# A change to a kernel

A Trainium2 kernel in raw Bass. Each change is traced through the code before it is run; then its result is given, and at the end why.

## The inputs

From the reference program:

~~~python
kernel_name = 'mk_dlrm_tower_d1_rec_r8_01dc1e'
~~~

The reference program's inputs, by name, type and shape:

~~~text
dense_ctx: float32 [1024, 16]
ids: int32 [1024, 32]
tbl_0: float32 [125000, 16]
tbl_1: float32 [1250, 16]
tbl_2: float32 [1000, 16]
tbl_3: float32 [125000, 16]
tbl_4: float32 [125000, 16]
tbl_5: float32 [1250, 16]
tbl_6: float32 [12500, 16]
tbl_7: float32 [1250, 16]
tbl_8: float32 [1000, 16]
tbl_9: float32 [1000, 16]
tbl_10: float32 [1250, 16]
tbl_11: float32 [125000, 16]
tbl_12: float32 [1250, 16]
tbl_13: float32 [12500, 16]
tbl_14: float32 [1250, 16]
tbl_15: float32 [1250, 16]
tbl_16: float32 [1000, 16]
tbl_17: float32 [1000, 16]
tbl_18: float32 [12500, 16]
tbl_19: float32 [125000, 16]
tbl_20: float32 [125000, 16]
tbl_21: float32 [1250, 16]
tbl_22: float32 [125000, 16]
tbl_23: float32 [125000, 16]
tbl_24: float32 [12500, 16]
tbl_25: float32 [125000, 16]
tbl_26: float32 [125000, 16]
tbl_27: float32 [125000, 16]
tbl_28: float32 [12500, 16]
tbl_29: float32 [125000, 16]
tbl_30: float32 [12500, 16]
tbl_31: float32 [1000, 16]
W_top1: float32 [272, 512]
b_top1: float32 [512]
W_top2: float32 [512, 256]
b_top2: float32 [256]
W_top3: float32 [256, 1]
L0_rec_W0: float32 [128, 1024]
L0_rec_b0: float32 [128]
L0_rec_W1: float32 [128, 2048]
L0_rec_b1: float32 [128]
L0_rec_W2: float32 [128, 2048]
L0_rec_b2: float32 [128]
~~~

## The kernel

This version passes the check below. Parts that the changes do not touch are left out, as marked.

~~~python
from contextlib import ExitStack
import concourse.bass as bass
from concourse import mybir
ALU = mybir.AluOpType
AXIS = mybir.AxisListType
ACT = mybir.ActivationFunctionType
F32 = mybir.dt.float32
F32R = mybir.dt.float32r
I32 = mybir.dt.int32
U32 = mybir.dt.uint32
P = 128
FIELDS = 32
EMBED = 16
HALF = 64
QUAD = 4
COLS = QUAD * P
TILES_PER_BLOCK = EMBED // QUAD
ITEM = 2
GROUP = 4
CHUNKS = FIELDS * HALF // P
GROUPS = CHUNKS // GROUP
ITEMS = CHUNKS // ITEM
XROWS = FIELDS + FIELDS // 2
DENSE = 16
COPY = 32
RUN = 8
WRAP = FIELDS - 2
BYTES = 4
TOP1, TOP2 = 512, 256
def number(t):
    return TILES_PER_BLOCK * t[0] + t[1]
def after(t, n):
    return (t[0], t[1] + n)
def uses_of_parity(t):
    return TILES_PER_BLOCK // 2 * t[0] + t[1] // 2 + 1
TAIL = (0, -1)
SLOT = [(1, 0), (1, 1), (2, 0), (1, 2), (2, 1), (1, 3), (0, 0), (2, 2), TAIL, (1, 4), (0, 1),
        (2, 3), (1, 5), (2, 4), (1, 6), (2, 5), (1, 7), (2, 6), (2, 7)]
EARLY = {-1: [TAIL, (0, 0), (0, 1)],
         0: [(1, 0), (1, 1), (1, 2), (1, 3), (1, 4), (0, 0), TAIL, (1, 5), (0, 1), (1, 6), (1, 7)]}
START = 2
WHOLE, BY_POOL, BY_DVE = range(3)
SPLIT = (BY_POOL, BY_DVE)
RING = (4, 4, 2)
WHOLE2 = (2, 6)
LAST_BY_DVE = [(2, 2), (2, 5), (2, 7)]
ADD_KEPT_AFTER = (1, 1)
KEPT = 4
FOLD_KEPT_AFTER = (2, 2)
LOOKUPS_AFTER = ((0, 0, 2, 0, 1, 2, 3), (0, 0, 1, 1, 1, 2, 2))
LOOKUPS_FIRST = (0, 1)
def kind_of(item, last):
    if item[0] < 2 or item == WHOLE2:
        return WHOLE
    return BY_DVE if last and item in LAST_BY_DVE else BY_POOL
FIRST_UNITS = {(2, 1): (1, 0, 0), (2, 3): (1, 0, 1), (2, 5): (1, 0, 2), (2, 7): (1, 0, 3)}
UNITS = [(1, 0, 0), (1, 0, 1), (1, 0, 2), (1, 0, 3), (2, 0, 0), (1, 1, 0), (1, 1, 1), (1, 1, 2), (1, 1, 3),
         (2, 0, 1), (2, 1, 0), (3, 0, 0), (2, 1, 1), (3, 1, 0)]
def units_to(unit, layers=(1, 2, 3)):
    return len([u for u in UNITS[:UNITS.index(unit) + 1] if u[0] in layers])
def slot_items(n, tiles):
    tile = {0: n + 1, 1: n, 2: n - 1}
    return [x for x in EARLY.get(n, SLOT) if 0 <= tile[x[0]] < tiles]
def of_kind(items, kind, last=False):
    return [x for x in items if x != TAIL and kind_of(x, last) == kind]
class Plan:
    def __init__(self, tiles):
        self.tiles = tiles
        self.steady = [len(of_kind(SLOT, kind)) for kind in (WHOLE, *SPLIT)]
        assert all(TILES_PER_BLOCK * n % ring == 0 for n, ring in zip(self.steady, RING))
    def items(self, s):
        return slot_items(number(s), self.tiles) if isinstance(s[0], int) else SLOT
    def is_last(self, s):
        return isinstance(s[0], int) and number(s) == self.tiles
    def kind(self, s, item):
        return kind_of(item, self.is_last(s))
    def before(self, kind, n):
        return sum(len(of_kind(slot_items(m, self.tiles), kind)) for m in range(-1, n))
    def rank(self, s, item):
        return of_kind(self.items(s), self.kind(s, item), self.is_last(s)).index(item)
    def entry(self, s, item):
        kind = self.kind(s, item)
        if isinstance(s[0], int):
            return self.before(kind, number(s)) + self.rank(s, item)
        return TILES_PER_BLOCK * self.steady[kind] * s[0] + self.before(kind, s[1]) + self.rank(s, item)
    def place(self, s, item, ring):
        kind = self.kind(s, item)
        if isinstance(s[0], int):
            return self.entry(s, item) % ring[kind]
        return (self.before(kind, s[1]) + self.rank(s, item)) % ring[kind]
def dlrm_tower(nc, dense_ctx, ids, tables, w_top1, b_top1, w_top2, b_top2, w_top3,
               w0, b0, w1, b1, w2, b2, xcols, out):
    batch = ids.shape[0]
    BLOCKS = batch // P
    TILES = BLOCKS * TILES_PER_BLOCK
    assert len(tables) == FIELDS
    plan = Plan(TILES)
    LAST0, LAST1, LAST2 = (0, GROUP // ITEM - 1), (1, ITEMS - 1), (2, ITEMS - 1)
    with ExitStack() as ctx:
        def sb(name, shape, dt=F32):
            return ctx.enter_context(nc.sbuf_tensor(name, shape, dt))
        def sb_at(name, shape, dt=F32):
            size = BYTES
            for n in shape[1:]:
                size *= n
            tensor = sb(name, shape, dt)
            return tensor, nc.sbuf_base - size
        def over(name, shape, dt, address):
            return nc.alloc_sbuf_tensor_at(name, shape, dt, offset=address)
        def ps(name, shape):
            return ctx.enter_context(nc.psum_tensor(name, shape, F32))
        def sem(name):
            return ctx.enter_context(nc.semaphore(name))
        w0T = sb("w0T", [P, GROUP, P])
        w0T_tail = sb("w0T_tail", [P, P], F32R)
        w1T = sb("w1T", [P, CHUNKS, P])
        w2T_high = sb("w2T_high", [P, CHUNKS, P], F32R)
        w2T_low = sb("w2T_low", [P, CHUNKS, P], F32R)
        w2T_whole = sb("w2T_whole", [P, ITEM, P])
        wt3 = sb("wt3", [P, TOP2 // P])
        dense_parts = sb("dense_parts", [P, batch], F32R)
        wt_dense_parts = sb("wt_dense_parts", [P, TOP1], F32R)
        ident = sb("ident", [P, P])
        bias0 = sb("bias0", [P, 1])
        bias1 = sb("bias1", [P, 1])
        bias_kept = sb("bias_kept", [P, 1])
        bias_last = sb("bias_last", [P, 1])
        neg_last = sb("neg_last", [P, 1])
        last_tiles = sb("last_tiles", [P, 1])
        bt1 = sb("bt1", [P, TOP1 // P])
        bt2 = sb("bt2", [P, TOP2 // P])
        ids_sb = sb("ids_sb", [P, BLOCKS, FIELDS], I32)
        ids_now = sb("ids_now", [P, FIELDS], I32)
        emb, emb_at = sb_at("emb", [P, FIELDS, EMBED])
# ... lines 135 to 139 left out
        spread, spread_at = zip(*[sb_at(f"spread{p}", [P, CHUNKS, COLS]) for p in range(2)])
# ... lines 141 to 144 left out
        high = [None] + [[sb(f"high{kind}{r}", [P, ITEM, COLS], F32R) for r in range(RING[kind])]
                         for kind in SPLIT]
        unsplit, low = [None], [None]
        for kind in SPLIT:
# ... lines 149 to 162 left out
        WT = [P, 2 * TOP1]
        wt1 = over("wt1", WT, F32, shifted_at)
        wt1_low = over("wt1_low", WT, F32R, shifted_at)
        wt1_high = over("wt1_high", WT, F32R, shifted_at + 2 * TOP1 * BYTES)
        wt2 = over("wt2", WT, F32, emb_at)
        wt2_low = over("wt2_low", WT, F32R, emb_at)
        wt2_high = over("wt2_high", WT, F32R, four_times_at)
        hidden1 = over("hidden1", [P, 2 * TOP1 // P, TOP1], F32, spread_at[0])
        hidden1_low = over("hidden1_low", [P, 2 * TOP1 // P, TOP1], F32R, spread_at[0])
        hidden1_high = over("hidden1_high", [P, 2 * TOP1 // P, TOP1], F32R, spread_at[0] + 2 * TOP1 // P * TOP1 * BYTES)
        y0 = ps("y0", [P, COLS])
        y1 = ps("y1", [P, COLS])
        y2 = [ps(f"y2_{p}", [P, COLS]) for p in range(2)]
        h0 = [ps(f"h0_{p}", [P, COLS]) for p in range(2)]
        h1 = ps("h1", [P, COLS])
        xT = ps("xT", [P, COLS])
        prep = [bank[:, :].rearrange("p (a b) -> p a b", b=P) for bank in y2]
        s_ids = sem("s_ids")
        s_w0 = sem("s_w0")
        s_w1 = sem("s_w1")
        s_w2 = sem("s_w2")
        s_ordered = sem("s_ordered")
        s_dense = sem("s_dense")
        s_biases = sem("s_biases")
        s_wt1 = sem("s_wt1")
        s_wt2 = sem("s_wt2")
# ... lines 189 to 208 left out
        s_xrows = sem("s_xrows")
        s_xcols = sem("s_xcols")
        s_unwrapped = sem("s_unwrapped")
        s_rotated = sem("s_rotated")
        s_first = sem("s_first")
        s_first_rows = sem("s_first_rows")
        s_shifted = sem("s_shifted")
        s_shifted_tail = sem("s_shifted_tail")
        s_spread = [[sem(f"s_spread{p}{g}") for g in range(GROUPS)] for p in range(2)]
        s_made = [sem(f"s_made{kind}") for kind in (WHOLE, *SPLIT)]
        s_high = [None] + [sem(f"s_high{kind}") for kind in SPLIT]
        s_low = [None] + [sem(f"s_low{kind}") for kind in SPLIT]
        s_used = [sem(f"s_used{kind}") for kind in (WHOLE, *SPLIT)]
        s_tail = sem("s_tail")
        s_tail_high = sem("s_tail_high")
        s_tail_low = sem("s_tail_low")
        s_tail_used = sem("s_tail_used")
        s_h0 = sem("s_h0")
        s_h1 = sem("s_h1")
        s_kept0 = sem("s_kept0")
        s_kept1 = sem("s_kept1")
        s_sum_kept = sem("s_sum_kept")
        s_sum2 = sem("s_sum2")
        s_z = sem("s_z")
        s_top_high = sem("s_top_high")
# ... lines 234 to 238 left out
        s_out = sem("s_out")
        flat = lambda ap: ap.rearrange("p a b -> p (a b)")
        w1_raw = flat(spread[0][:, 0:6, :])
        w2_raw = flat(spread[0][:, 6:12, :])
        w0_raw = flat(spread[0][:, 12:14, :])
        w0_wide = flat(spread[1][:, 9:13, :])
        w0_dist = flat(spread[0][:, 14:16, :])
        w_turned = [flat(prod[r][:, :, :]) for r in range(4)]
        dense_wide = flat(spread[1][:, 0:2, :]).rearrange("p (n c) -> p n c", c=P)
        wt_dense = spread[1][:, 2, :]
        unwrapped = flat(spread[1][:, 3:4, :])[:, 0:QUAD * XROWS]
        rotated = [spread[1][:, 4 + c, :] for c in range(GROUP + 1)]
        first_shifted = [y1, y2[0], y2[1], h1, h0[1]]
        FIRST_ORDER = [GROUP, 0, 1, 2, 3]
        y_rows = [acc_kept, acc_last]
        unit_bank = {(1, 0, 0): y0, (1, 0, 1): y1, (1, 0, 2): h0[0], (1, 0, 3): h0[1],
                     (1, 1, 0): y1, (1, 1, 1): h0[0], (1, 1, 2): h0[1], (1, 1, 3): h1,
                     (2, 0, 0): xT, (2, 0, 1): y0, (2, 1, 0): xT, (2, 1, 1): y0,
                     (3, 0, 0): y2[0], (3, 1, 0): y2[1]}
        PREP_GROUPS = 2 + 2 * GROUPS
        block = ctx.enter_context(nc.Block())
        @block.sync
        def _(sp):
            sp.dma_start(ids_sb[:, :, :], ids.rearrange("(n p) f -> p n f", p=P)).then_inc(s_ids, 16)
            sp.dma_start(w0_raw, w0[:, :]).then_inc(s_w0, 16)
            ALL, MORE = FIELDS * HALF, (CHUNKS + WRAP - FIELDS) * HALF
            for to, of in ((slice(0, ALL), slice(0, ALL)), (slice(ALL, ALL + MORE), slice(0, MORE))):
                sp.dma_start(w1_raw[0:HALF, to], w1[HALF:P, of]).then_inc(s_w1, 16)
                sp.dma_start(w1_raw[HALF:P, to], w1[0:HALF, of]).then_inc(s_w1, 16)
            for to, of in ((slice(0, ALL), slice(0, ALL)), (slice(ALL, ALL + MORE), slice(0, MORE))):
                sp.dma_start(w2_raw[:, to], w2[:, of]).then_inc(s_w2, 16)
            for to, of in ((bias0[HALF:P, :], b0[HALF:P]), (bias1[0:HALF, :], b1[HALF:P]),
                           (bias_kept[0:HALF, :], b0[0:HALF]), (bias_kept[HALF:P, :], b1[0:HALF]),
                           (bias_last[:, :], b2)):
                sp.dma_start(to, of.rearrange("(p a) -> p a", a=1)).then_inc(s_biases, 16)
            def load_shifted(t):
                sp.wait_ge(s_xrows, number(t) + 1)
# ... lines 276 to 288 left out
            def load_spread(t, g):
                x = xcols[number(t)]
                k = t[1]
                if not (isinstance(t[0], int) and number(t) < 2):
                    item = (2, GROUP // ITEM * (g + 1) - 1)
                    sp.wait_ge(s_made[plan.kind(after(t, -1), item)], plan.entry(after(t, -1), item) + 1)
                sp.dma_start(spread[k % 2][:, GROUP * g:GROUP * (g + 1), :],
                             bass.AP(x.tensor, x.offset + GROUP * g * COLS,
                                     [[2 * COLS, P // RUN], [0, RUN], [1, GROUP * COLS]])
                             ).then_inc(s_spread[k % 2][g], 16)
            def load_factors(t):
                load_shifted(t)
                if not isinstance(t[0], int) or number(t) >= 1:
                    load_spread(after(t, -1), GROUPS - 1)
                for g in range(GROUPS - 1):
                    load_spread(t, g)
# ... lines 305 to 322 left out
            load_spread((BLOCKS - 1, START + 1), GROUPS - 1)
            sp.wait_ge(s_made[WHOLE], plan.entry((BLOCKS - 1, TILES_PER_BLOCK - 2), LAST0) + 1)
            sp.dma_start(wt1[:, :].rearrange("p (c n) -> p c n", n=TOP1),
                         w_top1[0:2 * P, :].rearrange("(c p) n -> p c n", p=P)).then_inc(s_wt1, 16)
# ... lines 327 to 335 left out
        def _(pool):
# ... lines 337 to 342 left out
            def next_ids(b):
                pool.tensor_copy(ids_now[:, :], ids_sb[:, bass.ds(b, 1), :]).then_inc(s_now, 1)
                pool.wait_ge(s_now, b + 1)
                pool.sem_inc(s_block, 1)
            def begin(b):
                pool.wait_ge(s_looked, 16 * FIELDS * b)
                pool.wait_ge(s_emb, b)
                next_ids(b)
            def look_up(f):
                pool.indirect_dma_start(
                    out=looked_up[:, f, :], out_offset=None, in_=tables[f][:, :],
                    in_offset=bass.IndirectOffsetOnAxis(ap=ids_now[:, f:f + 1].bitcast(U32), axis=0),
                ).then_inc(s_looked, 16)
            def split_low(s, item):
                e, kind = plan.entry(s, item), BY_POOL
                pool.wait_ge(s_high[kind], e + 1)
                r = plan.place(s, item, RING)
                pool.tensor_tensor(low[kind][r][:, :, :], unsplit[kind][r][:, :, :],
                                   high[kind][r][:, :, :].bitcast(F32), ALU.subtract).then_inc(s_low[kind], 1)
            def split_tail(s):
                pool.wait_ge(s_tail_high, number(s) + 2)
                pool.wait_ge(s_tail_used, number(s) + 1)
                pool.tensor_tensor(tail_parts[:, :], tail[:, :], tail_high[:, :].bitcast(F32),
                                   ALU.subtract).then_inc(s_tail_low, 1)
            def slot(s):
                quarter = (s[1] + 2) % TILES_PER_BLOCK
                b = s[0] + (s[1] + 2) // TILES_PER_BLOCK + 1
                left = list(range(FIELDS // TILES_PER_BLOCK)) if not isinstance(b, int) or b < BLOCKS else []
                items = plan.items(s)
                mine = of_kind(items, BY_POOL, plan.is_last(s))
                def look_up_some(count):
                    for _ in range(count):
                        if left:
                            look_up(FIELDS // TILES_PER_BLOCK * quarter + left.pop(0))
                if TAIL in items and not mine:
                    split_tail(s)
                if mine:
                    look_up_some(LOOKUPS_FIRST[quarter > 0])
                for n, item in enumerate(mine):
                    split_low(s, item)
                    if TAIL in items and item == (2, 2):
                        split_tail(s)
                    if item == (2, 2) and left and quarter == 0:
                        begin(b)
                    look_up_some(LOOKUPS_AFTER[quarter > 0][n])
                for f in left:
                    look_up(FIELDS // TILES_PER_BLOCK * quarter + f)
# ... lines 390 to 403 left out
        def _(pe):
            def turn(n, chunks, rows, source):
                if n >= 2:
                    pe.wait_ge(s_stored, n - 1)
                for c in range(chunks):
                    last = pe.transpose(prep[n % 2][0:rows, c, :], source(c), ident[:, :])
                last.then_inc(s_turned, 1)
            pe.wait_ge(s_ident, 1)
            pe.wait_ge(s_sym, 10)
# ... lines 413 to 419 left out
            for b in range(BLOCKS):
                last = pe.transpose((y0, y1)[b // GROUP][:, P * (b % GROUP):P * (b % GROUP + 1)], dense_wide[:, b, :],
                                    ident[:, :])
            last.then_inc(s_denseT, 1)
            def turn_x(t):
                pe.wait_ge(s_four, number(t) + 1)
                if not (isinstance(t[0], int) and number(t) == 0):
                    pe.wait_ge(s_xrows, number(t))
                    pe.wait_ge(s_made[WHOLE], plan.entry(after(t, -2), LAST0) + 1)
                for e in range(QUAD):
                    last = pe.transpose(xT[:, P * e:P * (e + 1)],
                                        four_times[:, e, :, :].rearrange("p a f -> p (a f)"), ident[:, :])
                last.then_inc(s_xT, 1)
            def accumulator(s, layer):
                return y2[(s[1] - 1) % 2] if layer == 2 else (y0, y1)[layer]
            def begin_layer(s, layer):
                if layer == 0:
                    pe.wait_ge(s_kept0, number(s) + 1)
                elif layer == 1:
                    pe.wait_ge(s_kept1, number(s))
                elif not isinstance(s[0], int) or number(s) >= 2:
                    pe.wait_ge(s_sum2, number(s) - 2 + 1)
            def multiply(s, item):
                layer, n = item
                y = accumulator(s, layer)
                if n == 0:
                    begin_layer(s, layer)
                e, kind = plan.entry(s, item), plan.kind(s, item)
                if kind == WHOLE:
                    z = prod[plan.place(s, item, RING)]
                    pe.wait_ge(s_made[kind], e + 1)
                    for c in range(ITEM):
                        w = w2T_whole[:, c, :] if layer == 2 else (w0T, w1T)[layer][:, ITEM * n + c, :]
                        last = pe.matmul(y[:, :], w, z[:, c, :], start=(n == 0 and c == 0),
                                         stop=(item in (LAST0, LAST1) and c == ITEM - 1))
                    last.then_inc(s_used[kind], 1)
                else:
                    z = high[kind][plan.place(s, item, RING)]
                    pe.wait_ge(s_high[kind], e + 1)
                    for c in range(ITEM):
                        for w in (w2T_high, w2T_low):
                            pe.matmul(y[:, :], w[:, ITEM * n + c, :], z[:, c, :],
                                      start=(n == 0 and c == 0 and w is w2T_high), stop=False)
            def multiply_low(s, item):
                layer, n = item
                if item == TAIL:
                    pe.wait_ge(s_tail_low, number(s) + 2)
                    pe.matmul(y0[:, :], w0T_tail[:, :], tail_parts[:, :], start=False, stop=False).then_inc(s_tail_used, 1)
                    return
                kind = plan.kind(s, item)
                z = low[kind][plan.place(s, item, RING)]
                pe.wait_ge(s_low[kind], plan.entry(s, item) + 1)
                for c in range(ITEM):
                    last = pe.matmul(accumulator(s, layer)[:, :], w2T_high[:, ITEM * n + c, :],
                                     z[:, c, :], start=False, stop=(item == LAST2 and c == ITEM - 1))
                last.then_inc(s_used[kind], 1)
            def slot(s, between={}):
                items = plan.items(s)
                nxt = after(s, 2)
                turn_after = (2, 4) if (2, 4) in items else items[-1]
                waiting = None
                for item in items:
                    if item != TAIL:
                        multiply(s, item)
                    if waiting:
                        multiply_low(s, waiting)
                    waiting = item if item == TAIL or plan.kind(s, item) != WHOLE else None
                    if item in between:
                        first_unit(between[item])
                    if item == turn_after and (not isinstance(s[0], int) or number(nxt) < TILES):
                        if waiting and item == items[-1]:
                            multiply_low(s, waiting)
                            waiting = None
                        turn_x(nxt)
                if waiting:
                    multiply_low(s, waiting)
            turn_x((0, 0))
            pe.wait_ge(s_dense_parts, 1)
            for n, c in enumerate(FIRST_ORDER):
                pe.wait_ge(s_rotated, n + 1)
                for e in range(QUAD):
                    last = pe.transpose(first_shifted[c][:, P * e:P * (e + 1)], rotated[c][:, P * e:P * (e + 1)], ident[:, :])
                last.then_inc(s_first, 1)
            for k in range(-1, START):
                slot((0, k))
# ... lines 505 to 507 left out
            def three_passes(y, w_high, w_low, z_high, z_low, start=False, stop=False):
                pe.matmul(y, w_high, z_high, start=start, stop=False)
                pe.matmul(y, w_low, z_high, start=False, stop=False)
                return pe.matmul(y, w_high, z_low, start=False, stop=stop)
            def top1(unit, col):
                _, n, m = unit
                rows = slice(TOP1 * n, TOP1 * (n + 1))
                cols = slice(TOP1 * col + P * m, TOP1 * col + P * (m + 1))
                return three_passes(unit_bank[unit][:, :], wt1_high[:, cols], wt1_low[:, cols],
                                    z_high[n][col][:, :], z_low[col][:, rows], stop=(col == 1))
            def top1_dense(unit):
                _, n, m = unit
                pe.matmul(unit_bank[unit][:, :], wt_dense_parts[:, P * m:P * (m + 1)],
                          dense_parts[:, TOP1 * n:TOP1 * (n + 1)], start=True, stop=False)
            def top2(unit):
# ... lines 523 to 527 left out
                for c in range(TOP1 // P):
                    cols = slice(TOP2 * c + P * m, TOP2 * c + P * (m + 1))
                    of = TOP1 // P * n + c
                    last = three_passes(unit_bank[unit][:, :], wt2_high[:, cols], wt2_low[:, cols],
                                        hidden1_high[:, of, :], hidden1_low[:, of, :],
                                        start=(c == 0), stop=(c == TOP1 // P - 1))
                last.then_inc(s_top, 1)
            def top3(unit):
                _, n, _ = unit
                pe.wait_ge(s_relu, units_to((2, n, 1), (1, 2)))
                pe.wait_ge(s_sum2, TILES - 1 + n + 1)
                for c in range(TOP2 // P):
                    last = pe.matmul(unit_bank[unit][0:1, :], wt3[:, c:c + 1], prod[2 * n + c][:, 0, :],
                                     start=(c == 0), stop=(c == TOP2 // P - 1))
                last.then_inc(s_top, 1)
            def first_unit(unit):
                if unit == (1, 0, 0):
                    pe.wait_ge(s_top_high, 3)
                    pe.wait_ge(s_top_low, 3)
                    pe.wait_ge(s_kept1, TILES)
                top1_dense(unit)
                top1(unit, 0)
                top1(unit, 1).then_inc(s_top, 1)
# ... lines 551 to 553 left out
            second = [u for u in UNITS if u[:2] == (1, 1)]
            pe.wait_ge(s_made[plan.kind((BLOCKS - 1, TILES_PER_BLOCK), LAST2)],
                       plan.entry((BLOCKS - 1, TILES_PER_BLOCK), LAST2) + 1)
            pe.wait_ge(s_top_high, 5)
# ... lines 558 to 574 left out
        def _(act):
            TOP_HIGH_AFTER = {(TILES - 1, (2, 2)): (0, 1), (TILES - 1, (2, 3)): (2,), (TILES - 1, (2, 4)): (3,),
                              (TILES, (2, 4)): (4,)}
            RELU_AFTER = {(TILES, (2, 3)): (1, 0, 0), (TILES, (2, 5)): (1, 0, 1), (TILES, (2, 7)): (1, 0, 2)}
            for r, (raw, s_w, landed) in enumerate(((w1_raw, s_w1, 64), (w1_raw, s_w1, 64), (w2_raw, s_w2, 32), (w2_raw, s_w2, 32))):
                act.wait_ge(s_w, landed)
                for half in range(2):
                    first = (2 * GROUP * (r % 2) + CHUNKS * half) * HALF
                    last = act.copy(w_turned[r].rearrange("p (c h i j) -> p h c i j", h=2, i=HALF // RUN, j=RUN)[:, half],
                                    bass.AP(raw.tensor, raw.offset + first,
                                            [list(raw.ap[0]), [HALF, 2 * GROUP], [2 * HALF + RUN, HALF // RUN], [1, RUN]]))
                last.then_inc(s_ordered, 1)
            act.wait_ge(s_biases, 5 * 16)
            act.wait_ge(s_zero, 1)
# ... lines 589 to 591 left out
            act.wait_ge(s_dense, 16 * 2 * P // COPY)
            act.copy(wt_dense_parts[:, :], wt_dense).then_inc(s_dense_high, 1)
            def take_rows(t):
                b = t[0] + t[1] // TILES_PER_BLOCK
                act.wait_ge(s_looked, 16 * FIELDS * (b + 1))
                act.copy(emb[:, :, :], looked_up[:, :, :]).then_inc(s_emb, 1)
            def repeat_fields(t):
                q = t[1] % TILES_PER_BLOCK
                act.wait_ge(s_emb, t[0] + t[1] // TILES_PER_BLOCK + 1)
                act.wait_ge(s_xT, number(t))
                act.copy(four_times[:, :, :, :],
                         emb[:, :, QUAD * q:QUAD * (q + 1)].rearrange("p f e -> p e f").unsqueeze(2).to_broadcast(
                             [P, QUAD, GROUP, FIELDS])).then_inc(s_four, 1)
            def take_x(t):
                act.wait_ge(s_xT, number(t) + 1)
                act.wait_ge(s_xcols, 16 * number(t))
                act.copy(xrows[:, :], xT[0:XROWS, :]).then_inc(s_xrows, 1)
            def go_on(h, y, half, bias, s_h):
                lanes = slice(half * HALF, half * HALF + HALF)
                for to in (slice(0, HALF), slice(HALF, P)):
                    last = act.activation(h[to, :], y[lanes, :], ACT.Relu, bias=bias[lanes, :])
                last.then_inc(s_h, 1)
            def keep(t, y, half, s_kept):
                lanes = slice(half * HALF, half * HALF + HALF)
                act.activation(kept[t[1] % KEPT][lanes, :], y[lanes, :], ACT.Relu,
                               bias=bias_kept[lanes, :]).then_inc(s_kept, 1)
            def split_high(s, item):
                e, kind = plan.entry(s, item), plan.kind(s, item)
                act.wait_ge(s_made[kind], e + 1)
                r = plan.place(s, item, RING)
                act.copy(high[kind][r][:, :, :], unsplit[kind][r][:, :, :]).then_inc(s_high[kind], 1)
            def next_h0(s):
                act.wait_ge(s_used[WHOLE], plan.entry(s, LAST0) + 1)
                go_on(h0[(s[1] + 1) % 2], y0, 1, bias0, s_h0)
                if not isinstance(s[0], int) or number(s) >= 2:
                    act.wait_ge(s_sum_kept, number(s) - 1)
                keep(after(s, 1), y0, 0, s_kept0)
            def slot(s):
                items = plan.items(s)
                nxt = after(s, 2)
                more = not isinstance(s[0], int) or number(nxt) < TILES
                ready_after = (2, 2) if (2, 2) in items else (0, 0)
                h0_after = (2, 4) if (2, 4) in items else None
                x_after = (2, 5) if (2, 5) in items else None
                for item in items:
                    if item == TAIL:
                        act.wait_ge(s_tail, number(s) + 2)
                        act.wait_ge(s_tail_low, number(s) + 1)
                        act.copy(tail[0:HALF, :].bitcast(F32R), tail[0:HALF, :])
                        act.copy(tail_high[HALF:P, :], tail[HALF:P, :]).then_inc(s_tail_high, 1)
                    elif plan.kind(s, item) != WHOLE:
                        split_high(s, item)
                    if isinstance(s[0], int) and (number(s), item) in TOP_HIGH_AFTER:
                        for part in TOP_HIGH_AFTER[number(s), item]:
                            top_high(part)
                    if isinstance(s[0], int) and (number(s), item) in RELU_AFTER:
                        if item == (2, 3):
                            act.wait_ge(s_top_b, 3 * 16)
                        relu(RELU_AFTER[number(s), item])
                    if more and item == x_after:
                        take_x(nxt)
                    if item == h0_after and LAST0 in items:
                        next_h0(s)
                    if more and item == ready_after:
                        if nxt[1] % TILES_PER_BLOCK == 0:
                            take_rows(nxt)
                        repeat_fields(nxt)
                if h0_after is None and LAST0 in items:
                    next_h0(s)
                if more and x_after is None:
                    take_x(nxt)
                if LAST1 in items:
                    act.wait_ge(s_used[WHOLE], plan.entry(s, LAST1) + 1)
                    if LAST2 in items:
                        act.wait_ge(s_made[plan.kind(s, LAST2)], plan.entry(s, LAST2) + 1)
                    go_on(h1, y1, 0, bias1, s_h1)
                    keep(s, y1, 1, s_kept1)
            def top_high(part):
                n, col = part // 4, part % 4 % 2
                if part in (0, 1, 4):
# ... lines 672 to 682 left out
                else:
                    act.wait_ge(s_z, 2 * BLOCKS + col)
                    copy = act.copy(z_high[1][col][:, :], (z_kept, z_last)[col][:, TOP1:2 * TOP1])
                copy.then_inc(s_top_high, 1)
            def relu(unit):
                layer, n, m = unit
                act.wait_ge(s_top, units_to(unit))
                bank = unit_bank[unit][:, :]
                if layer == 1:
                    of = TOP1 // P * n + m
                    act.activation(hidden1[:, of, :], bank, ACT.Relu, bias=bt1[:, m:m + 1])
                    act.activation(hidden1_high[:, of, :], bank, ACT.Relu, bias=bt1[:, m:m + 1]).then_inc(s_relu, 1)
                else:
                    act.activation(prod[2 * n + m][:, 0, :], bank, ACT.Relu, bias=bt2[:, m:m + 1]).then_inc(s_relu, 1)
# ... lines 697 to 699 left out
            for n, c in enumerate(FIRST_ORDER):
                act.wait_ge(s_first, n + 1)
                act.copy(shifted_tail[:, :] if c == GROUP else shifted[:, c, :], first_shifted[c][:, :]).then_inc(
                    s_first_rows, 1)
            for k in range(-1, START):
# ... lines 705 to 716 left out
        def _(dve):
# ... lines 718 to 726 left out
            def diagonal(ap, width, start, count):
                return bass.AP(ap.tensor, ap.offset + start, [list(ap.ap[0]), [width + 1, count]])
            H = FIELDS // 2
# ... lines 730 to 745 left out
            homes += [w2T_high[:, GROUP * g:GROUP * (g + 1), :] for g in range(GROUPS)]
            lows = {2 + GROUPS + g: w2T_low[:, GROUP * g:GROUP * (g + 1), :] for g in range(GROUPS)}
            for n, home in enumerate(homes):
                dve.wait_ge(s_turned, n + 1)
                source = prep[1][:, 0, :] if n == 1 else prep[n % 2]
                if n == 1:
                    dve.tensor_copy(home, source).then_inc(s_tail_w, 1)
                    dve.wait_ge(s_tail_w, 1)
                    for quarter in (1, 3):
                        lanes = slice(FIELDS * quarter, FIELDS * (quarter + 1))
                        last = dve.tensor_tensor(w0T_tail[lanes, :], source[lanes, :],
                                                 w0T_tail[lanes, :].bitcast(F32), ALU.subtract)
                    last.then_inc(s_stored, 1)
                elif n in lows:
                    if WHOLE2[1] // (GROUP // ITEM) == n - 2 - GROUPS:
                        of = ITEM * WHOLE2[1] % GROUP
                        dve.tensor_copy(w2T_whole[:, :, :], source[:, of:of + ITEM, :])
                    dve.tensor_copy(home, source).then_inc(s_w_high, 1)
                    dve.wait_ge(s_w_high, sorted(lows).index(n) + 1)
                    dve.tensor_tensor(lows[n], source, home.bitcast(F32), ALU.subtract).then_inc(s_stored, 1)
                else:
                    dve.tensor_copy(home, source).then_inc(s_stored, 1)
            dve.wait_ge(s_biases, 5 * 16)
            dve.tensor_scalar(neg_last[:, :], bias_last[:, :], -1.0, None, ALU.mult).then_inc(s_neg, 1)
            dve.tensor_scalar(last_tiles[:, :], bias_last[:, :], float(TILES_PER_BLOCK), None, ALU.mult).then_inc(s_neg, 1)
            dve.wait_ge(s_neg, 2)
            dve.wait_ge(s_stored, PREP_GROUPS)
            dve.wait_ge(s_dense_high, 1)
            for lanes in (slice(COPY, 2 * COPY), slice(3 * COPY, P)):
# ... lines 775 to 778 left out
            dve.tensor_tensor(wt_dense_parts[HALF:P, :], wt_dense[HALF:P, :], wt_dense_parts[HALF:P, :].bitcast(F32),
                              ALU.subtract).then_inc(s_dense_parts, 1)
            dve.sem_inc(s_sum2, 1)
            dve.sem_inc(s_z, 1)
# ... lines 783 to 793 left out
            def multiply(s, item):
                layer, n = item
                t = after(s, {0: 1, 1: 0, 2: -1}[layer])
                if isinstance(s[0], int) and number(s) == -1:
                    dve.wait_ge(s_first_rows, {TAIL: 1, (0, 0): 3, (0, 1): 5}[item])
                elif item == (0, 0):
                    dve.wait_ge(s_shifted, 16 * GROUP * number(t))
                if item == (0, 0):
                    dve.wait_ge(s_xT, number(t) + 1)
                if item == TAIL:
                    if not isinstance(t[0], int) or number(t) > 0:
                        dve.wait_ge(s_shifted_tail, 16 * GROUP * number(t))
                    dve.wait_ge(s_tail_low, number(t))
                    dve.tensor_tensor(tail[:, :], shifted_tail[:, :], xT[:, :], ALU.mult).then_inc(s_tail, 1)
                    return
                x = shifted if layer == 0 else spread[t[1] % 2]
                b = (xT, h0[t[1] % 2], h1)[layer]
                if layer == 1:
                    if n == 0:
                        dve.wait_ge(s_h0, number(t) + 1)
                    if n % (GROUP // ITEM) == 0:
                        dve.wait_ge(s_spread[t[1] % 2][n // (GROUP // ITEM)], 16 * uses_of_parity(t))
                if item == (2, 0):
                    dve.wait_ge(s_h1, number(t) + 1)
                e, kind = plan.entry(s, item), plan.kind(s, item)
                if not isinstance(e, int) or e >= RING[kind]:
                    dve.wait_ge(s_used[kind], e - RING[kind] + 1)
                r = plan.place(s, item, RING)
                z = prod[r][:, :, :] if kind == WHOLE else unsplit[kind][r][:, :, :]
                dve.tensor_tensor(z, x[:, ITEM * n:ITEM * (n + 1), :],
                                  b[:, :].unsqueeze(1).to_broadcast([P, ITEM, COLS]), ALU.mult).then_inc(s_made[kind], 1)
            def split_low(s, item):
                e, kind = plan.entry(s, item), BY_DVE
                dve.wait_ge(s_high[kind], e + 1)
                r = plan.place(s, item, RING)
                dve.tensor_tensor(low[kind][r][:, :, :], unsplit[kind][r][:, :, :],
                                  high[kind][r][:, :, :].bitcast(F32), ALU.subtract).then_inc(s_low[kind], 1)
            def first_of_block(t, col):
                if t[1] % TILES_PER_BLOCK:
                    return False
                b = t[0] + t[1] // TILES_PER_BLOCK
                if not isinstance(b, int) or b > 0:
                    dve.wait_ge(s_z, 2 * b + col)
                return True
            def add_kept(t):
                dve.wait_ge(s_kept0, number(t) + 1)
                dve.wait_ge(s_kept1, number(t) + 1)
                z = kept[t[1] % KEPT]
                if first_of_block(t, 0):
                    dve.tensor_copy(acc_kept[:, :], z[:, :]).then_inc(s_sum_kept, 1)
                else:
                    dve.wait_ge(s_sum_kept, number(t))
                    dve.tensor_tensor(acc_kept[:, :], acc_kept[:, :], z[:, :], ALU.add).then_inc(s_sum_kept, 1)
            def add_last(t):
                dve.wait_ge(s_used[plan.kind(after(t, 1), LAST2)], plan.entry(after(t, 1), LAST2) + 1)
                y = y2[t[1] % 2]
                if first_of_block(t, 1):
                    dve.tensor_scalar(acc_last[:, :], y[:, :], neg_last[:, :], last_tiles[:, :],
                                      ALU.max, ALU.add).then_inc(s_sum2, 1)
                else:
                    dve.wait_ge(s_sum2, number(t) + 1)
                    dve.scalar_tensor_tensor(out=acc_last[:, :], in0=y[:, :], scalar=neg_last[:, :],
                                             in1=acc_last[:, :], op0=ALU.max, op1=ALU.add).then_inc(s_sum2, 1)
            def fold(acc, z, t):
                b = t[0] + t[1] // TILES_PER_BLOCK
                dve.tensor_reduce(z[:, bass.ds(P * b, P)], acc[:, :].rearrange("p (e b) -> p b e", b=P),
                                  AXIS.X, ALU.add).then_inc(s_z, 1)
            def fold_kept(t):
                if t[1] % TILES_PER_BLOCK == TILES_PER_BLOCK - 1:
                    dve.wait_ge(s_sum_kept, number(t) + 1)
                    fold(acc_kept, z_kept, t)
            def fold_last(t):
                if t[1] % TILES_PER_BLOCK == TILES_PER_BLOCK - 1:
                    dve.wait_ge(s_sum2, number(t) + 1 + 1)
                    fold(acc_last, z_last, t)
            TOP_LOW_AFTER = {(TILES - 1, (2, 4)): (0, 1), (TILES - 1, (2, 5)): (2,), (TILES - 1, (2, 6)): (3,),
                             (TILES, (2, 5)): (4,)}
            HIDDEN_AFTER = {(TILES, (2, 4)): (1, 0, 0), (TILES, (2, 6)): (1, 0, 1), (TILES, (2, 7)): (1, 0, 2)}
            def top_low(part):
                dve.wait_ge(s_top_high, part + 1)
                n, col = part // 4, part % 2
                if part in (2, 3):
                    low, raw, high = ((wt1_low, wt1, wt1_high), (wt2_low, wt2, wt2_high))[part - 2]
                    dve.tensor_tensor(low[:, :], raw[:, :], high[:, :].bitcast(F32), ALU.subtract).then_inc(s_top_low, 1)
                else:
                    rows = slice(TOP1 * n, TOP1 * (n + 1))
                    dve.tensor_tensor(z_low[col][:, rows], (z_kept, z_last)[col][:, rows],
                                      z_high[n][col][:, :].bitcast(F32), ALU.subtract).then_inc(s_top_low, 1)
            def hidden_low(unit):
                _, n, m = unit
                dve.wait_ge(s_relu, units_to(unit, (1, 2)))
                of = TOP1 // P * n + m
                dve.tensor_tensor(hidden1_low[:, of, :], hidden1[:, of, :], hidden1_high[:, of, :].bitcast(F32),
                                  ALU.subtract).then_inc(s_hidden_low, 1)
            def slot(s):
                waiting = None
                items = plan.items(s)
                for item in items:
                    mine = item != TAIL and plan.kind(s, item) == BY_DVE
                    multiply(s, item)
                    if waiting:
                        split_low(s, waiting)
                    waiting = item if mine else None
                    if s[1] >= START and item == ADD_KEPT_AFTER:
                        add_kept(after(s, -2))
                    if s[1] >= START and item == FOLD_KEPT_AFTER:
                        fold_kept(after(s, -2))
                    if plan.is_last(s) and item == (2, 0):
                        add_kept(after(s, -2))
                    if plan.is_last(s) and item == (2, 3):
                        add_kept(after(s, -1))
                        fold_kept(after(s, -1))
                    if item == (2, 3) and s[1] >= START:
                        add_last(after(s, -2))
                    if isinstance(s[0], int) and (number(s), item) in TOP_LOW_AFTER:
                        for part in TOP_LOW_AFTER[number(s), item]:
                            top_low(part)
                    if isinstance(s[0], int) and (number(s), item) in HIDDEN_AFTER:
                        hidden_low(HIDDEN_AFTER[number(s), item])
                    if item == (2, 4) and s[1] >= START:
                        fold_last(after(s, -2))
                if waiting:
                    split_low(s, waiting)
# ... lines 917 to 929 left out
            for n in range(2):
                dve.wait_ge(s_top, units_to((3, n, 0)))
                dve.tensor_copy(y_rows[n][0:1, :], unit_bank[3, n, 0][0:1, :]).then_inc(s_row, 1)
TABLES = FIELDS
def kernel(**inputs):
# ... lines 935 to 939 left out
    def dram(name):
        a = np.ascontiguousarray(inputs[name])
        arrays["in_" + name] = a
        return nc.dram_tensor("in_" + name, a.shape, mybir.dt.from_np(a.dtype), kind="ExternalInput").ap()
# ... lines 944 to 946 left out
    xcols = nc.dram_tensor("xcols", (tiles, XROWS, COLS), F32, kind="Internal").ap()
    out = nc.dram_tensor("out", (batch, 1), F32, kind="ExternalOutput").ap()
# ... lines 949 to 954 left out
~~~

## The check

Each version is built for the chip and then run in the instruction-level simulator with its race detector on. The run must end, and the outputs must be finite and agree with the reference within bounds. A version can fail by a data race, a semaphore race, a deadlock, NaN or inf, wrong values, a read of memory that it has not written, or a refusal by the build. The simulator fills memory that was never written with NaN and refuses most reads of bytes that still belong to an earlier tile. The race detector takes semaphore waits and drains, with what follows from them, as order. Queue order serves between TensorE's matmuls and transposes, except in the row-tile case below; on another engine it does not order a compute instruction's write after an earlier compute instruction's read, whatever the distance. It also counts as data races, when nothing orders them, two engines on one PSUM bank and 32-partition quadrant, reads included; two matmuls from different row tiles of one tiling mode into one bank and quadrant; and two Pool instructions in which different Q7 cores both read or both write the same 16 partitions, the cores being counted from each operand's start partition. A wait on an engine's compute instruction covers its earlier compute instructions. Most reads of SBUF or PSUM bytes last written under another tensor's name are refused, padding included.

## Change 1, to the kernel above

~~~diff
--- before.py
+++ after.py
@@ -36,13 +36,14 @@
 TAIL = (0, -1)
 SLOT = [(1, 0), (1, 1), (2, 0), (1, 2), (2, 1), (1, 3), (0, 0), (2, 2), TAIL, (1, 4), (0, 1),
         (2, 3), (1, 5), (2, 4), (1, 6), (2, 5), (1, 7), (2, 6), (2, 7)]
+MADE = SLOT[:-4] + [(2, 6), (2, 5), (1, 7), (2, 7)]
 EARLY = {-1: [TAIL, (0, 0), (0, 1)],
          0: [(1, 0), (1, 1), (1, 2), (1, 3), (1, 4), (0, 0), TAIL, (1, 5), (0, 1), (1, 6), (1, 7)]}
 START = 2
 WHOLE, BY_POOL, BY_DVE = range(3)
 SPLIT = (BY_POOL, BY_DVE)
 RING = (4, 4, 2)
-WHOLE2 = (2, 6)
+IN_PARTS = (2, 6)
 LAST_BY_DVE = [(2, 2), (2, 5), (2, 7)]
 ADD_KEPT_AFTER = (1, 1)
 KEPT = 4
@@ -50,9 +51,9 @@
 LOOKUPS_AFTER = ((0, 0, 2, 0, 1, 2, 3), (0, 0, 1, 1, 1, 2, 2))
 LOOKUPS_FIRST = (0, 1)
 def kind_of(item, last):
-    if item[0] < 2 or item == WHOLE2:
+    if item[0] < 2:
         return WHOLE
-    return BY_DVE if last and item in LAST_BY_DVE else BY_POOL
+    return BY_DVE if item in (LAST_BY_DVE if last else [IN_PARTS]) else BY_POOL
 FIRST_UNITS = {(2, 1): (1, 0, 0), (2, 3): (1, 0, 1), (2, 5): (1, 0, 2), (2, 7): (1, 0, 3)}
 UNITS = [(1, 0, 0), (1, 0, 1), (1, 0, 2), (1, 0, 3), (2, 0, 0), (1, 1, 0), (1, 1, 1), (1, 1, 2), (1, 1, 3),
          (2, 0, 1), (2, 1, 0), (3, 0, 0), (2, 1, 1), (3, 1, 0)]
@@ -61,6 +62,8 @@
 def slot_items(n, tiles):
     tile = {0: n + 1, 1: n, 2: n - 1}
     return [x for x in EARLY.get(n, SLOT) if 0 <= tile[x[0]] < tiles]
+def made_items(items):
+    return [x for x in MADE if x in items] if IN_PARTS in items else items
 def of_kind(items, kind, last=False):
     return [x for x in items if x != TAIL and kind_of(x, last) == kind]
 class Plan:
@@ -116,7 +119,6 @@
         w1T = sb("w1T", [P, CHUNKS, P])
         w2T_high = sb("w2T_high", [P, CHUNKS, P], F32R)
         w2T_low = sb("w2T_low", [P, CHUNKS, P], F32R)
-        w2T_whole = sb("w2T_whole", [P, ITEM, P])
         wt3 = sb("wt3", [P, TOP2 // P])
         dense_parts = sb("dense_parts", [P, batch], F32R)
         wt_dense_parts = sb("wt_dense_parts", [P, TOP1], F32R)
@@ -173,7 +175,8 @@
         y0 = ps("y0", [P, COLS])
         y1 = ps("y1", [P, COLS])
         y2 = [ps(f"y2_{p}", [P, COLS]) for p in range(2)]
-        h0 = [ps(f"h0_{p}", [P, COLS]) for p in range(2)]
+        h0 = ps("h0", [P, COLS])
+        part = ps("part", [P, COLS])
         h1 = ps("h1", [P, COLS])
         xT = ps("xT", [P, COLS])
         prep = [bank[:, :].rearrange("p (a b) -> p a b", b=P) for bank in y2]
@@ -218,6 +221,9 @@
         s_made = [sem(f"s_made{kind}") for kind in (WHOLE, *SPLIT)]
         s_high = [None] + [sem(f"s_high{kind}") for kind in SPLIT]
         s_low = [None] + [sem(f"s_low{kind}") for kind in SPLIT]
+        s_part = sem("s_part")
+        s_part_high = sem("s_part_high")
+        s_part_low = sem("s_part_low")
         s_used = [sem(f"s_used{kind}") for kind in (WHOLE, *SPLIT)]
         s_tail = sem("s_tail")
         s_tail_high = sem("s_tail_high")
@@ -248,11 +254,11 @@
         wt_dense = spread[1][:, 2, :]
         unwrapped = flat(spread[1][:, 3:4, :])[:, 0:QUAD * XROWS]
         rotated = [spread[1][:, 4 + c, :] for c in range(GROUP + 1)]
-        first_shifted = [y1, y2[0], y2[1], h1, h0[1]]
+        first_shifted = [y1, y2[0], y2[1], h1, part]
         FIRST_ORDER = [GROUP, 0, 1, 2, 3]
         y_rows = [acc_kept, acc_last]
-        unit_bank = {(1, 0, 0): y0, (1, 0, 1): y1, (1, 0, 2): h0[0], (1, 0, 3): h0[1],
-                     (1, 1, 0): y1, (1, 1, 1): h0[0], (1, 1, 2): h0[1], (1, 1, 3): h1,
+        unit_bank = {(1, 0, 0): y0, (1, 0, 1): y1, (1, 0, 2): h0, (1, 0, 3): part,
+                     (1, 1, 0): y1, (1, 1, 1): h0, (1, 1, 2): part, (1, 1, 3): h1,
                      (2, 0, 0): xT, (2, 0, 1): y0, (2, 1, 0): xT, (2, 1, 1): y0,
                      (3, 0, 0): y2[0], (3, 1, 0): y2[1]}
         PREP_GROUPS = 2 + 2 * GROUPS
@@ -449,7 +455,7 @@
                     z = prod[plan.place(s, item, RING)]
                     pe.wait_ge(s_made[kind], e + 1)
                     for c in range(ITEM):
-                        w = w2T_whole[:, c, :] if layer == 2 else (w0T, w1T)[layer][:, ITEM * n + c, :]
+                        w = (w0T, w1T)[layer][:, ITEM * n + c, :]
                         last = pe.matmul(y[:, :], w, z[:, c, :], start=(n == 0 and c == 0),
                                          stop=(item in (LAST0, LAST1) and c == ITEM - 1))
                     last.then_inc(s_used[kind], 1)
@@ -620,9 +626,16 @@
                 act.wait_ge(s_made[kind], e + 1)
                 r = plan.place(s, item, RING)
                 act.copy(high[kind][r][:, :, :], unsplit[kind][r][:, :, :]).then_inc(s_high[kind], 1)
+            def part_high(s, c):
+                e = plan.entry(s, IN_PARTS)
+                act.wait_ge((s_part, s_made[BY_DVE])[c], e + 1)
+                to = high[BY_DVE][plan.place(s, IN_PARTS, RING)]
+                act.copy(to[:, c, :], part[:, :]).then_inc((s_part_high, s_high[BY_DVE])[c], 1)
             def next_h0(s):
                 act.wait_ge(s_used[WHOLE], plan.entry(s, LAST0) + 1)
-                go_on(h0[(s[1] + 1) % 2], y0, 1, bias0, s_h0)
+                if LAST1 in plan.items(s):
+                    act.wait_ge(s_made[WHOLE], plan.entry(s, LAST1) + 1)
+                go_on(h0, y0, 1, bias0, s_h0)
                 if not isinstance(s[0], int) or number(s) >= 2:
                     act.wait_ge(s_sum_kept, number(s) - 1)
                 keep(after(s, 1), y0, 0, s_kept0)
@@ -631,15 +644,20 @@
                 nxt = after(s, 2)
                 more = not isinstance(s[0], int) or number(nxt) < TILES
                 ready_after = (2, 2) if (2, 2) in items else (0, 0)
-                h0_after = (2, 4) if (2, 4) in items else None
+                h0_after = (1, 7) if (2, 4) in items else None
                 x_after = (2, 5) if (2, 5) in items else None
-                for item in items:
+                last_slot = plan.is_last(s)
+                for item in made_items(items):
                     if item == TAIL:
                         act.wait_ge(s_tail, number(s) + 2)
                         act.wait_ge(s_tail_low, number(s) + 1)
                         act.copy(tail[0:HALF, :].bitcast(F32R), tail[0:HALF, :])
                         act.copy(tail_high[HALF:P, :], tail[HALF:P, :]).then_inc(s_tail_high, 1)
+                    elif item == IN_PARTS and not last_slot:
+                        part_high(s, 0)
                     elif plan.kind(s, item) != WHOLE:
+                        if item == LAST2 and not last_slot:
+                            part_high(s, 1)
                         split_high(s, item)
                     if isinstance(s[0], int) and (number(s), item) in TOP_HIGH_AFTER:
                         for part in TOP_HIGH_AFTER[number(s), item]:
@@ -757,9 +775,6 @@
                                                  w0T_tail[lanes, :].bitcast(F32), ALU.subtract)
                     last.then_inc(s_stored, 1)
                 elif n in lows:
-                    if WHOLE2[1] // (GROUP // ITEM) == n - 2 - GROUPS:
-                        of = ITEM * WHOLE2[1] % GROUP
-                        dve.tensor_copy(w2T_whole[:, :, :], source[:, of:of + ITEM, :])
                     dve.tensor_copy(home, source).then_inc(s_w_high, 1)
                     dve.wait_ge(s_w_high, sorted(lows).index(n) + 1)
                     dve.tensor_tensor(lows[n], source, home.bitcast(F32), ALU.subtract).then_inc(s_stored, 1)
@@ -807,7 +822,7 @@
                     dve.tensor_tensor(tail[:, :], shifted_tail[:, :], xT[:, :], ALU.mult).then_inc(s_tail, 1)
                     return
                 x = shifted if layer == 0 else spread[t[1] % 2]
-                b = (xT, h0[t[1] % 2], h1)[layer]
+                b = (xT, h0, h1)[layer]
                 if layer == 1:
                     if n == 0:
                         dve.wait_ge(s_h0, number(t) + 1)
@@ -822,6 +837,22 @@
                 z = prod[r][:, :, :] if kind == WHOLE else unsplit[kind][r][:, :, :]
                 dve.tensor_tensor(z, x[:, ITEM * n:ITEM * (n + 1), :],
                                   b[:, :].unsqueeze(1).to_broadcast([P, ITEM, COLS]), ALU.mult).then_inc(s_made[kind], 1)
+            def make_part(s, c):
+                e = plan.entry(s, IN_PARTS)
+                if c == 0 and (not isinstance(e, int) or e >= RING[BY_DVE]):
+                    dve.wait_ge(s_used[BY_DVE], e - RING[BY_DVE] + 1)
+                if c == 1:
+                    dve.wait_ge(s_part_low, e + 1)
+                elif not isinstance(e, int) or e >= 1:
+                    dve.wait_ge(s_low[BY_DVE], e)
+                dve.tensor_tensor(part[:, :], spread[(s[1] - 1) % 2][:, ITEM * IN_PARTS[1] + c, :], h1[:, :],
+                                  ALU.mult).then_inc((s_part, s_made[BY_DVE])[c], 1)
+            def part_low(s, c):
+                e = plan.entry(s, IN_PARTS)
+                dve.wait_ge((s_part_high, s_high[BY_DVE])[c], e + 1)
+                r = plan.place(s, IN_PARTS, RING)
+                dve.tensor_tensor(low[BY_DVE][r][:, c, :], part[:, :], high[BY_DVE][r][:, c, :].bitcast(F32),
+                                  ALU.subtract).then_inc((s_part_low, s_low[BY_DVE])[c], 1)
             def split_low(s, item):
                 e, kind = plan.entry(s, item), BY_DVE
                 dve.wait_ge(s_high[kind], e + 1)
@@ -888,9 +919,20 @@
             def slot(s):
                 waiting = None
                 items = plan.items(s)
-                for item in items:
-                    mine = item != TAIL and plan.kind(s, item) == BY_DVE
-                    multiply(s, item)
+                in_parts = IN_PARTS in items and not plan.is_last(s)
+                for item in made_items(items):
+                    whole_item = not (in_parts and item == IN_PARTS)
+                    mine = item != TAIL and whole_item and plan.kind(s, item) == BY_DVE
+                    if whole_item:
+                        multiply(s, item)
+                    else:
+                        make_part(s, 0)
+                    if in_parts and item == (2, 5):
+                        part_low(s, 0)
+                    if in_parts and item == LAST1:
+                        make_part(s, 1)
+                    if in_parts and item == LAST2:
+                        part_low(s, 1)
                     if waiting:
                         split_low(s, waiting)
                     waiting = item if mine else None
~~~

### Trace

1. The diff in order.
 - Adds `MADE`: `SLOT` with its last four items reordered to (2,6),(2,5),(1,7),(2,7).
 - Replaces `WHOLE2` by `IN_PARTS`; (2,6) becomes BY_DVE in ordinary slots and BY_POOL in the last.
 - Adds `made_items`.
 - Drops `w2T_whole` with its copy and its matmul use.
 - Replaces the `h0` pair by `h0` and a bank `part`; updates `first_shifted` and `unit_bank`.
 - Adds `s_part`, `s_part_high`, `s_part_low`.
 - ACT: adds `part_high`, an extra wait in `next_h0`, `h0_after` = (1,7), and loops over `made_items`.
 - DVE: adds `make_part` and `part_low`, and loops over `made_items`.

2. Counts and rings. A steady slot has 10 WHOLE (8 of layer 1, 2 of layer 0), 7 BY_POOL and 1 BY_DVE. Four times these is 40, 28 and 4, divisible by rings 4, 4 and 2, so the assert holds. PE, `entry` and `rank` use `SLOT` order while ACT and DVE use `MADE`. Does a kind change its internal order? WHOLE still ends (1,6),(1,7); BY_POOL still ends (2,5),(2,7); BY_DVE has one entry. In the last slot BY_POOL is (2,0),(2,1),(2,3),(2,4),(2,6) and BY_DVE is (2,2),(2,5),(2,7), both unchanged inside. Ranks agree.

3. Space and legality. PSUM is y0, y1, two y2, h0, part, h1 and xT: eight banks. SBUF shrinks. `make_part` reads spread (SBUF) and h1 (PSUM) and writes fp32 to PSUM: one PSUM input, a 4-byte write, within what the Trainium skill's PSUM page permits VectorE. `part_low` reads part (PSUM) and high (SBUF). The placement of `unsplit` and `low` is in left-out lines, so nothing is claimed about it.

4. `part` handshake, slot 1 (e=0). `make_part(0)` gives s_part=1; ACT copies to high c=0 and gives s_part_high=1; `part_low(0)` gives s_part_low=1; `make_part(1)` waits for that and gives s_made[BY_DVE]=1; ACT copies c=1 and gives s_high=1; `part_low(1)` gives s_low=1. The next `make_part(0)`, e=1, waits `s_low[BY_DVE]` at 1. No two accesses to the bank overlap. With e=2, `s_used` at 1 guards high[0] and low[0], and ACT inherits that through s_part. Before slot 1, ACT's read of the transposed tail in `part` is covered by `s_first_rows`.

5. Single h0. Can ACT overwrite it while DVE still multiplies? `next_h0` now has `act.wait_ge(s_made[WHOLE], plan.entry(s, LAST1) + 1)`, the last h0 reader of that tile. In slot -1 LAST1 is absent and no tile has yet read h0. In slot 0 `h0_after` is None, so it runs after the loop, and DVE needs only tile 0's h0 to reach LAST1. Closed.

6. h1 and spread. In an ordinary slot `make_part(1)` follows (1,7) and precedes the multiply of (2,7). The h1 overwrite and the g=3 `load_spread` both wait on s_made for (2,7), which covers the earlier DVE instruction.

7. Steady progress. DVE: make_part(0); (2,5); part_low(0); (1,7); make_part(1); (2,7); part_low(1). ACT: part_high(0); split (2,5); take_x; next_h0; part_high(1); split (2,7). part_low(0) needs only ACT's first copy; part_high(1) needs make_part(1), already issued before DVE waits for it. No cycle here.

8. Hooks keyed by item, slot TILES-1. `TOP_LOW_AFTER` has (2,5):(2,) and (2,6):(3,), and the order is now (2,6) first. `top_low(3)` waits s_top_high at 4, given by ACT after (2,4), so ACT does not depend on a later DVE item there. Does PE's wait for s_top_low at 3 now miss part 2? The parts go 0,1,3,2, so the count alone is met by part 3. But PE reaches `first_unit((1,0,0))` in slot TILES after (2,1), whose s_high needs DVE products made after `top_low(2)`. The read of `wt1_low` is thereby ordered. The load condition of wt2 and most of `top_high` are left out.

9. Hooks in slot TILES. `made_items` tests only `IN_PARTS in items`, and (2,6) is there, so this slot is reordered too: (2,0),(2,1),(2,2),(2,3),(2,4),(2,6),(2,5),(2,7). The hooks are unchanged:
 - ACT `RELU_AFTER`: (2,3) gives (1,0,0); (2,5) gives (1,0,1); (2,7) gives (1,0,2).
 - DVE `HIDDEN_AFTER`: (2,4) gives (1,0,0); (2,6) gives (1,0,1); (2,7) gives (1,0,2).
 In `SLOT` order (2,5) preceded (2,6), so relu (1,0,1) had its product made before DVE waited. Now the question is whether DVE waits for it too early.

10. DVE by hand. After (2,4), `hidden_low((1,0,0))` waits s_relu at 1; ACT gives it after (2,3). DVE then multiplies (2,6), `make_part` being off because the slot is last. It next calls `hidden_low((1,0,1))`, which runs `dve.wait_ge(s_relu, units_to(unit, (1, 2)))`. `units_to` counts (1,0,0) and (1,0,1): 2. The multiply of (2,5) comes only in the next trip.

11. ACT by hand. After (2,3) s_relu is 1. It splits (2,4) and (2,6), then takes (2,5), BY_DVE here. `split_high` first runs `act.wait_ge(s_made[kind], e + 1)`. BY_DVE entries before this slot number TILES-1, (2,2) is rank 0 and (2,5) is rank 1, so the wait is for TILES+1. DVE has given TILES: one per slot 1..TILES-1, plus (2,2). The relu of (1,0,1) stands after this split in the same trip.

12. Can anything else release either side? s_made[BY_DVE] is incremented by DVE's `multiply` and `make_part`, and DVE is blocked. s_relu is incremented by ACT's `relu`, whose second call is behind ACT's wait. PE and Pool increment neither in the printed lines. DVE waits for ACT and ACT for DVE, on every schedule.

13. Weighing. The part-bank handshake, single h0 and spread reuse close. The reordered final slot leaves a cycle: DVE holds at s_relu 2 before making (2,5), and ACT holds for (2,5) before the second relu. No race or wrong value among the printed lines is met earlier. The forecast is a deadlock in slot TILES; the left-out buffer placement is the remaining doubt about an earlier failure.

Verdict before the run: it deadlocks (chance of passing: 3 in 100).

### Result

The version deadlocked.

~~~text
DeadlockException: Deadlock detected!
simulate(): machine quiescent with 59 timeline(s) still parked — deadlock:
  core 0 I-2088: parked on SemWait { wait: SyncWait { sync_type: semaphore, id: 149, ant_name: Some("s_high2"), wait_mode: sem_ge_imm, wait_value: Some(33), wait_reg: None }, receive_overhead_ns: 29 }
  core 0 I-2108: parked on DeviceA
~~~

## Trying a fix

Steps 9 to 12 already found this fault. The wait for `s_high2` at 33 belongs to (2,5) of the last slot: slots 1 to 31 give 31 BY_DVE entries, (2,2) gives number 32, (2,5) number 33. A repair must make (2,5) before `hidden_low((1, 0, 1))`; nothing there goes in parts, so `SLOT` order suffices.

~~~diff
--- before.py
+++ after.py
@@ -63,6 +63,6 @@
     tile = {0: n + 1, 1: n, 2: n - 1}
     return [x for x in EARLY.get(n, SLOT) if 0 <= tile[x[0]] < tiles]
-def made_items(items):
-    return [x for x in MADE if x in items] if IN_PARTS in items else items
+def made_items(items, last):
+    return [x for x in MADE if x in items] if IN_PARTS in items and not last else items
 def of_kind(items, kind, last=False):
     return [x for x in items if x != TAIL and kind_of(x, last) == kind]
@@ -648,5 +648,5 @@
                 x_after = (2, 5) if (2, 5) in items else None
                 last_slot = plan.is_last(s)
-                for item in made_items(items):
+                for item in made_items(items, last_slot):
                     if item == TAIL:
                         act.wait_ge(s_tail, number(s) + 2)
@@ -921,5 +921,5 @@
                 items = plan.items(s)
                 in_parts = IN_PARTS in items and not plan.is_last(s)
-                for item in made_items(items):
+                for item in made_items(items, plan.is_last(s)):
                     whole_item = not (in_parts and item == IN_PARTS)
                     mine = item != TAIL and whole_item and plan.kind(s, item) == BY_DVE
~~~

In the last slot DVE makes (2,5) and then (2,6) before it waits for `s_relu` at 2, and ACT can split (2,5) and run that relu. Ranks stay the same, because only the order between kinds changes. Ordinary slots keep `MADE`, and no memory or semaphore is added. The remaining risk is a fault after the old stop, in the top layers, whose buffer placement and some waits are left out. That risk is modest. Chance of passing: 83 in 100.

The patched version passed the check.

The pass confirms that the cycle is gone. The patch cures it and gives up only the new order in slot TILES, where nothing is made in parts. Keying `HIDDEN_AFTER`'s (1, 0, 1) to (2, 5) would be another place (not run). The try's sentence that a repair must make (2,5) before `hidden_low((1, 0, 1))` was too strict: keying `RELU_AFTER`'s (1, 0, 1) to (2, 6) would also break this cycle, since ACT would then run that relu before it waits for (2,5) (not run). The three hunks were tested together, and the patched version was not run on a chip. The 31 entries assume that TILES is 32, which the shape of `ids` and the printed constants give.

## Why change 1 failed

Two in-order streams that wait on each other never go on; the rule comes from the code. Before the change, `SLOT` order protected these lines: DVE made (2,5) before (2,6) and only then called `hidden_low((1, 0, 1))`. A chip would hang too, since the waits are real semaphore waits (not run).

The trace in hindsight. The forecast was right, and by the right cause. Steps 9 to 12 decided it. The result bears on step 13's doubt: the stop lies in slot TILES, so the left-out placement caused no earlier one. Step 8 left part of `top_high` open; the out-of-turn `top_low` parts of slot TILES-1 remain in the patched version, whose pass shows that the check accepts them.

To carry over. When a list that drives two engines is reordered, walk each kind of slot, the final one where most items are gone included, and check each hook keyed by item: its wait must not precede the product that the other engine needs to answer it.
